# A change to a kernel

A Trainium2 kernel in raw Bass. Each change is traced through the code before it is run; then its result is given, and at the end why.

## The kernel

This version passes the check below.

~~~python
from contextlib import ExitStack
import concourse.bass as bass
from concourse import mybir
F32 = mybir.dt.float32
I32 = mybir.dt.int32
ALU = mybir.AluOpType
ACT = mybir.ActivationFunctionType
def build_tower(nc, dense, ids, tables, w_top1, b_top1, w_top2, b_top2, w_top3, w1, b1, w2, b2, out, gram_rows):
    B, DC = dense.shape
    NF = len(tables)
    K = tables[0].shape[1]
    H = w1.shape[0]
    N1, N2 = w_top1.shape[1], w_top2.shape[1]
    P = 128
    Q = P // K
    BT = P // Q
    UB = BT // 2
    TILES = B // P
    C1, C2 = N1 // P, N2 // P
    GA, GT = 8, 10
    T0 = 2 * GA
    assert NF == 2 * GA + GT and K == 32 and H == P
    def n_pairs(n):
        return n * (n + 1) // 2
    R_AA, R_UU = 0, n_pairs(GA)
    R_TT = 2 * n_pairs(GA)
    R_ONE = R_TT + n_pairs(GT)
    R1 = R_ONE + 1
    assert R1 == P
    N_AU = GA * GA
    R2 = N_AU + T0
    RS = R1 + R2
    L1, L2 = 1 + NF, GT + 1
    QS = NF + 2
    X_T = R1
    X_AU = X_T + T0 * GT
    RW = X_AU + N_AU
    NC2 = GT // 2
    NV = NF + NC2
    G0 = 7 * T0
    G1 = N_AU + 3 * T0
    assert RW <= 512 and 2 * N_AU == P and (GT - 7) * T0 == G1 - N_AU
    WA, WT = GA // 2 - 1, GT // 2 - 1
    S_U = GA + WA
    S_T = 2 * S_U
    SLOTS = S_T + GT + WT
    UNITS = 4
    with ExitStack() as ctx:
        def sb(name, shape, dt=F32):
            return ctx.enter_context(nc.sbuf_tensor(name, shape, dt))
        def ps(name):
            return ctx.enter_context(nc.psum_tensor(name, [P, 512], F32))
        def sem(name):
            return ctx.enter_context(nc.semaphore(name))
        early = sb("early", [P, NF * NF + 2 * NF * H])
        w1_raw = early[:, 0:NF * NF]
        w2_raw = early[:, NF * NF:NF * NF + NF * H]
        w2_t = early[:, NF * NF + NF * H:]
        m1 = early[:, 0:L1 * P]
        m2 = early[:, L1 * P:(L1 + NC2) * P]
        ms = early[:, (L1 + NC2) * P:(L1 + NC2 + GT) * P]
        assert (L1 + NC2 + GT) * P <= NF * NF + 2 * NF * H
        pairs = sb("pairs", [P, UNITS, UB, RS])
        block_e = sb("block_e", [P, UNITS, UB, Q, QS])
        cin = sb("cin", [P, NF * RW])[:]
        cross = sb("cross", [P, GT * N_AU])[:]
        w1_sym = sb("w1_sym", [P, RW])[:]
        gw_rows = sb("gw_rows", [P, G0 + G1])[:]
        cubic_w = sb("cubic_w", [P, NV, H])
        gram_w = sb("gram_w", [P, 3, H])
        gram = sb("gram", [P, 2, P])
        rows_e = sb("rows_e", [P, 2, NF * K])
        emb_t = sb("emb_t", [P, SLOTS, BT])
        wt1 = sb("wt1", [P, 3, N1])
        wt2 = sb("wt2", [P, C1, N2])
        wt3 = sb("wt3", [P, C2])
        dense_rows = sb("dense_rows", [P, TILES, DC])
        dense_t = sb("dense_t", [P, B])
        z_sb = sb("z_sb", [P, 2, P])
        h1_sb = sb("h1_sb", [P, C1, P])
        h2_sb = sb("h2_sb", [P, C2, P])
        y_all = sb("y_all", [1, B])
        ids_all = sb("ids_all", [P, TILES, NF], I32)
        ident = sb("ident", [P, P])
        bias1 = sb("bias1", [P, C1])
        bias2 = sb("bias2", [P, C2])
        bias_in = sb("bias_in", [P, 2])
        bias_z = sb("bias_z", [P, 1])
        ring = [ps(f"ring{i}") for i in range(4)]
        z2_bank, z1_bank = ps("z2_bank"), ps("z1_bank")
        h2_bank = ps("h2_bank")
        emb_p = ps("emb_p")
        def view(base, off, *dims):
            return bass.AP(base.tensor, base.offset + off, [list(base.ap[0])] + [list(d) for d in dims])
        pairs_flat = [pairs[:, u].rearrange("p b r -> p (b r)") for u in range(UNITS)]
        block_flat = [block_e[:, u].rearrange("p b q f -> p (b q f)") for u in range(UNITS)]
        emb = emb_t[:].rearrange("p s b -> p (s b)")
        ids_in, w1_in, w2_in, b_in = sem("ids_in"), sem("w1_in"), sem("w2_in"), sem("b_in")
        dense_in, mlp_in = sem("dense_in"), sem("mlp_in")
        gathered = [[sem(f"gathered_{part}{slot}") for part in ("au", "t")] for slot in range(2)]
        gram_out, gram_in, y_out = sem("gram_out"), sem("gram_in"), sem("y_out")
        ident0, ident_ready = sem("ident0"), sem("ident_ready")
        zeroed, init_ready, padded = sem("zeroed"), sem("init_ready"), sem("padded")
        w1_ready, gw_ready, bias_ready = sem("w1_ready"), sem("gw_ready"), sem("bias_ready")
        fold1, fold2 = sem("fold1"), sem("fold2")
        emb_ready, pairs_ready = sem("emb_ready"), sem("pairs_ready")
        ring_full, z_full, h2_full, y_full = sem("ring_full"), sem("z_full"), sem("h2_full"), sem("y_full")
        drained, diag_ready = sem("drained"), sem("diag_ready")
        z_ready, h2_ready, y_ready = sem("z_ready"), sem("h2_ready"), sem("y_ready")
        F_DENSE = 0
        F_W2T = F_DENSE + 2
        F_GW = F_W2T + -(-NF // 4)
        F_CIN = F_GW + 1
        F_M0 = F_CIN + NF
        HALF = 6
        F_CW = F_M0 + 2 * HALF
        F_T1 = F_CW + -(-NV // 4)
        PER_TILE = 2 * HALF + C1
        def half_fill(k, h):
            if k == 0:
                return F_M0 + h * HALF
            first = F_T1 + (k - 1) * PER_TILE
            return first + C1 + h * HALF if k == TILES - 1 else first + h * (HALF + C1)
        def layer1_fill(k):
            return F_T1 + k * PER_TILE + (HALF if k < TILES - 2 else 0)
        def half_end(k, h):
            return half_fill(k, h) + HALF
        PLAN = [(1, 0, 4), (1, 4, 4), (2, 0, 8), (1, 8, 4), (1, 12, 4), (2, 8, 8)]
        assert len(PLAN) == HALF
        EMB_AU, EMB = 5, 8
        MADE_AU, MADE_H0, MADE = 14, 20, 26
        N_INIT = Q + 1
        N_W1, N_GW = 21, 3
        N_FOLD1, N_FOLD2 = 35, 31
        WARM_UP = 24
        def rotations(n, d):
            if d == 0:
                return [(0, n, 0)]
            if 2 * d == n:
                return [(0, d, 0)]
            return [(0, n - d, 0), (n - d, d, n)]
        def batch(k):
            return slice(k * P, (k + 1) * P)
        def diagonal(source, at, u, h, q, c0, n):
            lanes = slice(q * K, (q + 1) * K)
            return (view(block_flat[u][lanes], q * QS + 1 + c0, [Q * QS, UB], [1, n]),
                    view(source[lanes], at * BT + h * UB, [1, UB], [BT, n]))
        block = ctx.enter_context(nc.Block())
        @block.sync
        def _(sp):
            sp.dma_start(ids_all[:], ids.rearrange("(t p) f -> p t f", p=P)).then_inc(ids_in, 16)
            sp.dma_start(w1_raw, w1.rearrange("h i j -> h (i j)")).then_inc(w1_in, 16)
            sp.dma_start(w2_raw, w2.rearrange("h i l -> h (i l)")).then_inc(w2_in, 16)
            sp.dma_start(bias_in[:, 0:1], b1.rearrange("(h a) -> h a", a=1)).then_inc(b_in, 16)
            sp.dma_start(bias_in[:, 1:2], b2.rearrange("(h a) -> h a", a=1)).then_inc(b_in, 16)
            sp.dma_start(wt1[:, 0:2, :], w_top1[0:2 * P, :].rearrange("(c p) n -> p c n", p=P)).then_inc(mlp_in, 16)
            sp.wait_ge(padded, 2)
            sp.dma_start(wt1[0:DC, 2, :], w_top1[2 * P:2 * P + DC, :]).then_inc(mlp_in, 16)
            sp.dma_start(wt2[:], w_top2.rearrange("(c p) n -> p c n", p=P)).then_inc(mlp_in, 16)
            with nc.allow_non_contiguous_dma(reason="small vectors onto the partitions"):
                sp.dma_start(wt3[:], w_top3.rearrange("(c p) a -> p (c a)", p=P)).then_inc(mlp_in, 16)
                sp.dma_start(bias1[:], b_top1.rearrange("(c p) -> p c", p=P)).then_inc(mlp_in, 16)
                sp.dma_start(bias2[:], b_top2.rearrange("(c p) -> p c", p=P)).then_inc(mlp_in, 16)
            rows = gram_rows.rearrange("i l b -> (i l) b")
            singles = rows[0:GT * T0, :].rearrange("(t s) b -> s t b", s=T0)
            for k in range(TILES):
                sp.wait_ge(drained, half_end(k, 1))
                sp.dma_start(singles, ms[N_AU:R2].rearrange("p (t b) -> p t b", b=P)).then_inc(gram_out, 16)
                sp.wait_ge(gram_out, k * 16 + 16)
                sp.dma_start(gram[0:G0, 0, :], rows[0:G0, :]).then_inc(gram_in, 16)
                sp.dma_start(gram[N_AU:G1, 1, :], rows[G0:GT * T0, :]).then_inc(gram_in, 16)
            sp.wait_ge(y_ready, TILES)
            sp.dma_start(out.rearrange("b a -> a b"), y_all[:]).then_inc(y_out, 16)
            sp.wait_ge(y_out, 16)
        @block.gpsimd
        def _(pool):
            nc.gpsimd.memset(ident[:], 0.0).then_inc(ident0, 1)
            pool.wait_ge(ident0, 1)
            nc.gpsimd.affine_select(out=ident[:], in_=ident[:], pattern=[[-1, P]], compare_op=ALU.not_equal,
                                    fill=1.0, base=0, channel_multiplier=1).then_inc(ident_ready, 1)
            pool.wait_ge(ids_in, 16)
            for k in range(TILES):
                for f in range(NF):
                    if k >= 2 and f == 0:
                        pool.wait_ge(emb_ready, (k - 2) * EMB + EMB_AU)
                    if k >= 2 and f == T0:
                        pool.wait_ge(emb_ready, (k - 2) * EMB + EMB)
                    nc.gpsimd.indirect_dma_start(
                        out=rows_e[:, k % 2, f * K:(f + 1) * K], out_offset=None, in_=tables[f],
                        in_offset=bass.IndirectOffsetOnAxis(ap=ids_all[:, k, f:f + 1], axis=0),
                    ).then_inc(gathered[k % 2][0 if f < T0 else 1], 16)
        @block.vector
        def _(dve):
            def add(dst, a, b, signal):
                nc.vector.tensor_tensor(dst, a, b, ALU.add).then_inc(signal, 1)
            def copy(dst, src, signal):
                nc.vector.tensor_copy(dst, src).then_inc(signal, 1)
            nc.vector.memset(wt1[:, 2, :], 0.0).then_inc(padded, 1)
            nc.vector.memset(dense_t[:], 0.0).then_inc(padded, 1)
            for u in range(UNITS):
                nc.vector.memset(block_e[:, u], 0.0).then_inc(zeroed, 1)
            dve.wait_ge(zeroed, UNITS)
            blocks = block_e[:].rearrange("p u b q f -> p (u b q f)")
            for q in range(Q):
                nc.vector.memset(view(blocks[q * K:(q + 1) * K], q * QS, [Q * QS, UNITS * UB], [QS - 1, 2]),
                                 1.0).then_inc(init_ready, 1)
            all_pairs = pairs[:].rearrange("p u b r -> p (u b r)")
            nc.vector.memset(view(all_pairs, R_ONE, [RS, UNITS * UB]), 1.0).then_inc(init_ready, 1)
            dve.wait_ge(w1_in, 16)
            dve.wait_ge(b_in, 32)
            for groups, n, f0, at in ((2, GA, 0, R_AA), (1, GT, T0, R_TT)):
                own, step = [GA * (NF + 1), groups], [n_pairs(n), groups]
                copy(view(w1_sym, at, step, [1, n]), view(w1_raw, f0 * (NF + 1), own, [NF + 1, n]), w1_ready)
                for d in range(1, n // 2 + 1):
                    for i, m, wrap in rotations(n, d):
                        a, b = f0 + i, f0 + i + d - wrap
                        add(view(w1_sym, at + d * n + i, step, [1, m]),
                            view(w1_raw, a * NF + b, own, [NF + 1, m]),
                            view(w1_raw, b * NF + a, own, [NF + 1, m]), w1_ready)
            copy(view(w1_sym, R_ONE, [1, 1]), bias_in[:, 0:1], w1_ready)
            add(view(w1_sym, X_T, [GT, T0], [1, GT]), view(w1_raw, T0, [NF, T0], [1, GT]),
                view(w1_raw, T0 * NF, [1, T0], [NF, GT]), w1_ready)
            add(view(w1_sym, X_AU, [GA, GA], [1, GA]), view(w1_raw, GA, [NF, GA], [1, GA]),
                view(w1_raw, GA * NF, [1, GA], [NF, GA]), w1_ready)
            nc.vector.tensor_scalar(bias_z[:], bias_in[:, 1:2], float(K), None, ALU.mult).then_inc(bias_ready, 1)
            dve.wait_ge(w1_ready, N_W1)
            copy(view(gw_rows, 0, [T0, 7], [1, T0]), view(w1_sym, X_T, [1, 7], [GT, T0]), gw_ready)
            copy(view(gw_rows, G0, [1, N_AU]), view(w1_sym, X_AU, [1, N_AU]), gw_ready)
            copy(view(gw_rows, G0 + N_AU, [T0, GT - 7], [1, T0]),
                 view(w1_sym, X_T + 7, [1, GT - 7], [GT, T0]), gw_ready)
            folds = [(R_AA, GA, 0, 2, T0, GT, X_T, GT, 1),
                     (R_AA, GA, 0, 1, GA, GA, X_AU, GA, 1),
                     (R_UU, GA, GA, 1, 0, GA, X_AU, 1, GA),
                     (R_TT, GT, T0, 1, 0, T0, X_T, 1, GT)]
            def fold(term, signal):
                for row, n, f0, groups, l0, nl, x0, xi, xl in folds:
                    for d in range(term, n // 2 + 1):
                        for i, m, wrap in rotations(n, d):
                            j = i + d - wrap
                            of, with_ = (i, j) if term == 0 else (j, i)
                            dst = view(cin, l0 * RW + row + d * n + i, [n_pairs(n), groups], [RW, nl], [1, m])
                            src = view(cin, (f0 + of) * RW + x0 + with_ * xi,
                                       [GA * (RW + xi), groups], [xl, nl], [RW + xi, m])
                            add(dst, dst, src, signal)
                cells = view(cross, 0, [N_AU, GT], [GA, GA], [1, GA])
                if term == 0:
                    add(cells, view(cin, T0 * RW + X_AU, [RW, GT], [GA, GA], [1, GA]),
                        view(cin, GA * RW + X_T, [1, GT], [GT, GA], [RW, GA]), signal)
                else:
                    add(cells, cells, view(cin, X_T + GA * GT, [1, GT], [RW, GA], [GT, GA]), signal)
            def transposed(k, dst, f, n):
                nc.vector.transpose(dst, rows_e[:, k % 2, f * K:(f + n) * K]).then_inc(emb_ready, 1)
            def slots(s, n):
                return view(emb, s * BT, [1, n * BT])
            def product(u, at, a, b, *dims):
                dst = view(pairs_flat[u], at, [RS, UB], *[[d, n] for d, _, _, n in dims])
                in0 = view(emb_p[:], a, [1, UB], *[[x * BT, n] for _, x, _, n in dims])
                in1 = view(emb, b, [1, UB], *[[y * BT, n] for _, _, y, n in dims])
                nc.vector.tensor_tensor(dst, in0, in1, ALU.mult).then_inc(pairs_ready, 1)
            def make_au(k):
                dve.wait_ge(gathered[k % 2][0], (k // 2 + 1) * 16 * T0)
                if k:
                    dve.wait_ge(pairs_ready, k * MADE)
                    dve.wait_ge(diag_ready, k * Q)
                transposed(k, slots(0, GA), 0, GA)
                transposed(k, slots(S_U, GA), GA, GA)
                transposed(k, emb_p[:, 0:T0 * BT], 0, T0)
                transposed(k, slots(GA, WA), 0, WA)
                transposed(k, slots(S_U + GA, WA), GA, WA)
                dve.wait_ge(emb_ready, k * EMB + EMB_AU)
                for h in range(2):
                    u = k % 2 * 2 + h
                    if k >= 2:
                        dve.wait_ge(ring_full, half_end(k - 2, h))
                    for g, (row, slot) in enumerate(((R_AA, 0), (R_UU, S_U))):
                        product(u, row, g * GA * BT + h * UB, slot * BT + h * UB, (GA, 0, 1, GA // 2), (1, 1, 1, GA))
                    dst = view(pairs_flat[u], R_AA + GA // 2 * GA, [RS, UB], [n_pairs(GA), 2], [1, GA // 2])
                    nc.vector.tensor_tensor(
                        dst, view(emb_p[:], h * UB, [1, UB], [GA * BT, 2], [BT, GA // 2]),
                        view(emb, GA // 2 * BT + h * UB, [1, UB], [S_U * BT, 2], [BT, GA // 2]),
                        ALU.mult).then_inc(pairs_ready, 1)
                    product(u, R1, h * UB, S_U * BT + h * UB, (GA, 1, 0, GA), (1, 0, 1, GA))
                    copy(view(pairs_flat[u], R1 + N_AU, [RS, UB], [1, T0]),
                         view(emb_p[:], h * UB, [1, UB], [BT, T0]), pairs_ready)
                for q in range(Q):
                    copy(*diagonal(emb_p, 0, k % 2 * 2 + 1, 1, q, 0, T0), pairs_ready)
            def make_t(k):
                dve.wait_ge(gathered[k % 2][1], (k // 2 + 1) * 16 * GT)
                transposed(k, slots(S_T, GT), T0, GT)
                transposed(k, slots(S_T + GT, WT), T0, WT)
                dve.wait_ge(pairs_ready, k * MADE + MADE_AU)
                transposed(k, emb_p[:, 0:GT * BT], T0, GT)
                dve.wait_ge(emb_ready, k * EMB + EMB)
                for h in range(2):
                    u = k % 2 * 2 + h
                    product(u, R_TT, h * UB, S_T * BT + h * UB, (GT, 0, 1, GT // 2), (1, 1, 1, GT))
                    half = GT // 2
                    product(u, R_TT + half * GT, h * UB, (S_T + half) * BT + h * UB, (1, 1, 1, half))
                    for q in range(Q):
                        copy(*diagonal(emb_p, 0, u, h, q, T0, GT), pairs_ready)
            dve.wait_ge(init_ready, N_INIT)
            make_au(0)
            dve.wait_ge(drained, F_M0)
            fold(0, fold1)
            make_t(0)
            dve.wait_ge(fold1, N_FOLD1)
            fold(1, fold2)
            for k in range(1, TILES):
                make_au(k)
                make_t(k)
        @block.tensor
        def _(pe):
            pe.wait_ge(ident_ready, 1)
            for _ in range(WARM_UP):
                nc.tensor.matmul(ring[3][:, 0:P], ident[:], ident[:], start=True, stop=True)
            pe.wait_ge(dense_in, 16)
            for c in range(2):
                for t in range(4):
                    mm = nc.tensor.transpose(ring[c][0:DC, t * P:(t + 1) * P], dense_rows[:, c * 4 + t, :], ident[:])
                mm.then_inc(ring_full, 1)
            def ring_bank(n):
                if n >= 4:
                    pe.wait_ge(drained, n - 3)
                return ring[n % 4]
            pe.wait_ge(w2_in, 16)
            w2v = w2_raw.rearrange("h (i l) -> h i l", l=NF)
            for n in range(F_W2T, F_GW):
                bank = ring_bank(n)
                for c, f in enumerate(range((n - F_W2T) * 4, min((n - F_W2T) * 4 + 4, NF))):
                    mm = nc.tensor.transpose(bank[:, c * H:(c + 1) * H], w2v[:, :, f], ident[:])
                mm.then_inc(ring_full, 1)
            pe.wait_ge(gw_ready, N_GW)
            bank = ring_bank(F_GW)
            nc.tensor.transpose(bank[:, 0:H], w1_sym[:, 0:R1], ident[:])
            nc.tensor.transpose(bank[0:G0, H:2 * H], gw_rows[:, 0:G0], ident[:])
            nc.tensor.transpose(bank[0:G1, 2 * H:3 * H], gw_rows[:, G0:G0 + G1], ident[:]).then_inc(ring_full, 1)
            pe.wait_ge(drained, F_GW)
            for f in range(NF):
                bank = ring_bank(F_CIN + f)
                nc.tensor.matmul(bank[:, 0:RW], w2_t[:, f * H:(f + 1) * H], w1_sym,
                                 start=True, stop=True).then_inc(ring_full, 1)
            def moments(k, h):
                u = k % 2 * 2 + h
                if h == 0:
                    pe.wait_ge(diag_ready, k * Q + Q)
                pe.wait_ge(pairs_ready, k * MADE + (MADE, MADE_H0)[h == 0])
                for s, (stationary, b0, nb) in enumerate(PLAN):
                    bank = ring_bank(half_fill(k, h) + s)
                    r0, rows, f0, cols = (0, R1, 0, L1) if stationary == 1 else (R1, R2, 1 + T0, L2)
                    for b in range(b0, b0 + nb):
                        to = (b - b0) * Q * cols
                        mm = nc.tensor.matmul(bank[0:rows, to:to + Q * cols], pairs[:, u, b, r0:r0 + rows],
                                              view(block_flat[u], b * Q * QS + f0, [QS, Q], [1, cols]),
                                              start=True, stop=True)
                    mm.then_inc(ring_full, 1)
            def cubic_weights():
                pe.wait_ge(fold2, N_FOLD2)
                for n in range(F_CW, F_T1):
                    bank = ring_bank(n)
                    for c, v in enumerate(range((n - F_CW) * 4, min((n - F_CW) * 4 + 4, NV))):
                        rows = cin[:, v * RW:v * RW + R1] if v < NF else cross[:, (v - NF) * P:(v - NF + 1) * P]
                        mm = nc.tensor.transpose(bank[:, c * H:(c + 1) * H], rows, ident[:])
                    mm.then_inc(ring_full, 1)
            def sums(k):
                pe.wait_ge(drained, F_T1 if k == 0 else half_end(k, 1))
                for v in range(NV):
                    rhs = m1[:, (1 + v) * P:(2 + v) * P] if v < NF else m2[:, (v - NF) * P:(v - NF + 1) * P]
                    mm = nc.tensor.matmul(z2_bank[:, 0:P], cubic_w[:, v, :], rhs, start=(v == 0), stop=(v == NV - 1))
                mm.then_inc(z_full, 1)
                nc.tensor.matmul(z1_bank[:, 0:P], gram_w[:, 0, :], m1[:, 0:P], start=True, stop=False)
                pe.wait_ge(gram_in, k * 32 + 32)
                nc.tensor.matmul(z1_bank[:, 0:P], gram_w[0:G0, 1, :], gram[0:G0, 0, :], start=False, stop=False)
                nc.tensor.matmul(z1_bank[:, 0:P], gram_w[0:G1, 2, :], gram[0:G1, 1, :],
                                 start=False, stop=True).then_inc(z_full, 1)
            def layer1(k):
                for m in range(C1):
                    bank = ring_bank(layer1_fill(k) + m)
                    cols = slice(m * P, (m + 1) * P)
                    nc.tensor.matmul(bank[:, 0:P], wt1[:, 2, cols], dense_t[:, batch(k)], start=True, stop=False)
                    pe.wait_ge(z_ready, k * 2 + 1)
                    nc.tensor.matmul(bank[:, 0:P], wt1[:, 1, cols], z_sb[:, 1, :], start=False, stop=False)
                    pe.wait_ge(z_ready, k * 2 + 2)
                    nc.tensor.matmul(bank[:, 0:P], wt1[:, 0, cols], z_sb[:, 0, :],
                                     start=False, stop=True).then_inc(ring_full, 1)
            def layer2(k):
                for m in range(C2):
                    for c in range(C1):
                        if m == 0:
                            pe.wait_ge(drained, layer1_fill(k) + c + 1)
                        mm = nc.tensor.matmul(h2_bank[:, m * P:(m + 1) * P], wt2[:, c, m * P:(m + 1) * P],
                                              h1_sb[:, c, :], start=(c == 0), stop=(c == C1 - 1))
                mm.then_inc(h2_full, 1)
            def layer3(k):
                pe.wait_ge(h2_ready, k * C2 + C2)
                for c in range(C2):
                    mm = nc.tensor.matmul(h2_bank[0:1, C2 * P:(C2 + 1) * P], wt3[:, c:c + 1], h2_sb[:, c, :],
                                          start=(c == 0), stop=(c == C2 - 1))
                mm.then_inc(y_full, 1)
            pe.wait_ge(init_ready, N_INIT)
            moments(0, 0)
            moments(0, 1)
            cubic_weights()
            sums(0)
            pe.wait_ge(mlp_in, 16 * 6)
            for k in range(1, TILES - 1):
                moments(k, 0)
                layer1(k - 1)
                moments(k, 1)
                layer2(k - 1)
                sums(k)
                layer3(k - 1)
            for k in (TILES - 2, TILES - 1):
                if k == TILES - 1:
                    moments(k, 0)
                    moments(k, 1)
                    sums(k)
                layer1(k)
                layer2(k)
                layer3(k)
        @block.scalar
        def _(act):
            act.dma_start(dense_rows[:], dense.rearrange("(t p) c -> p t c", p=P)).then_inc(dense_in, 16)
            def drain(n, dst, rows, cols):
                act.wait_ge(ring_full, n + 1)
                nc.scalar.activation(dst, ring[n % 4][0:rows, 0:cols], ACT.Copy).then_inc(drained, 1)
            act.wait_ge(padded, 2)
            for c in range(2):
                drain(F_DENSE + c, dense_t[0:DC, c * 4 * P:(c + 1) * 4 * P], DC, 4 * P)
            for n in range(F_W2T, F_GW):
                at = (n - F_W2T) * 4 * H
                cols = min(4 * H, NF * H - at)
                drain(n, w2_t[:, at:at + cols], P, cols)
            act.wait_ge(ring_full, F_GW + 1)
            nc.scalar.activation(gram_w[:, 0, :], ring[F_GW % 4][:, 0:H], ACT.Copy)
            nc.scalar.activation(gram_w[0:G0, 1:3, :].rearrange("p c h -> p (c h)"), ring[F_GW % 4][0:G0, H:3 * H],
                                 ACT.Copy).then_inc(drained, 1)
            for f in range(NF):
                drain(F_CIN + f, cin[:, f * RW:(f + 1) * RW], P, RW)
            def first_diagonal(k):
                act.wait_ge(emb_ready, k * EMB + 2)
                for q in range(Q):
                    lanes = slice(q * K, (q + 1) * K)
                    nc.scalar.activation(
                        view(block_flat[k % 2 * 2][lanes], q * QS + 1, [Q * QS, UB], [GA, 2], [1, GA]),
                        view(emb[lanes], 0, [1, UB], [S_U * BT, 2], [BT, GA]), ACT.Copy).then_inc(diag_ready, 1)
            def moments(k, h):
                for s, (stationary, b0, nb) in enumerate(PLAN):
                    n = half_fill(k, h) + s
                    bank = ring[n % 4]
                    act.wait_ge(ring_full, n + 1)
                    at = h * UB + b0
                    to, blocks = [BT, Q], [1, nb]
                    if stationary == 1:
                        nc.scalar.activation(view(m1, at, to, [P, L1], blocks),
                                             view(bank[:], 0, [L1, Q], [1, L1], [Q * L1, nb]),
                                             ACT.Copy).then_inc(drained, 1)
                        continue
                    low = slice(0, N_AU)
                    for odd in range(2):
                        nc.scalar.activation(view(m2[odd * N_AU:(odd + 1) * N_AU], at, to, [P, NC2], blocks),
                                             view(bank[low], odd, [L2, Q], [2, NC2], [Q * L2, nb]), ACT.Copy)
                    nc.scalar.activation(view(gram[low].rearrange("p c b -> p (c b)"), P + at, to, blocks),
                                         view(bank[low], GT, [L2, Q], [Q * L2, nb]), ACT.Copy)
                    nc.scalar.activation(view(ms[N_AU:R2], at, to, [P, GT], blocks),
                                         view(bank[N_AU:R2], 0, [L2, Q], [1, GT], [Q * L2, nb]),
                                         ACT.Copy).then_inc(drained, 1)
            def sums(k):
                act.wait_ge(z_full, k * 2 + 1)
                nc.scalar.activation(z_sb[:, 1, :], z2_bank[:, 0:P], ACT.Identity, bias=bias_z[:]).then_inc(z_ready, 1)
                act.wait_ge(z_full, k * 2 + 2)
                nc.scalar.activation(z_sb[:, 0, :], z1_bank[:, 0:P], ACT.Copy).then_inc(z_ready, 1)
            def layer1(k):
                for m in range(C1):
                    n = layer1_fill(k) + m
                    act.wait_ge(ring_full, n + 1)
                    nc.scalar.activation(h1_sb[:, m, :], ring[n % 4][:, 0:P], ACT.Relu,
                                         bias=bias1[:, m:m + 1]).then_inc(drained, 1)
            def layer2(k):
                act.wait_ge(h2_full, k + 1)
                for m in range(C2):
                    nc.scalar.activation(h2_sb[:, m, :], h2_bank[:, m * P:(m + 1) * P], ACT.Relu,
                                         bias=bias2[:, m:m + 1]).then_inc(h2_ready, 1)
            def layer3(k):
                act.wait_ge(y_full, k + 1)
                nc.scalar.activation(y_all[:, batch(k)], h2_bank[0:1, C2 * P:(C2 + 1) * P],
                                     ACT.Copy).then_inc(y_ready, 1)
            act.wait_ge(init_ready, N_INIT)
            first_diagonal(0)
            moments(0, 0)
            moments(0, 1)
            cw = cubic_w[:].rearrange("p v h -> p (v h)")
            for n in range(F_CW, F_T1):
                at = (n - F_CW) * 4 * H
                cols = min(4 * H, NV * H - at)
                drain(n, cw[:, at:at + cols], P, cols)
            act.wait_ge(bias_ready, 1)
            act.wait_ge(mlp_in, 16 * 6)
            for k in range(1, TILES - 1):
                first_diagonal(k)
                sums(k - 1)
                if k >= 2:
                    layer3(k - 2)
                moments(k, 0)
                layer1(k - 1)
                moments(k, 1)
                layer2(k - 1)
            first_diagonal(TILES - 1)
            for k in (TILES - 2, TILES - 1):
                sums(k)
                if k == TILES - 2:
                    layer3(k - 1)
                layer1(k)
                layer2(k)
                layer3(k)
                if k == TILES - 2:
                    moments(k + 1, 0)
                    moments(k + 1, 1)
_TABLES = [f"tbl_{f}" for f in range(26)]
_INS = ["dense_ctx", "ids"] + _TABLES + ["W_top1", "b_top1", "W_top2", "b_top2", "W_top3",
                                         "L0_rec_W1", "L0_rec_b1", "L0_rec_W2", "L0_rec_b2"]
def kernel(**inputs):
    import numpy as _np
    import concourse.bacc as _bacc
    from concourse import mybir as _mybir
    from concourse.bass_utils import run_bass_kernel_spmd as _run
    nc = _bacc.Bacc("TRN2", target_bir_lowering=False, num_devices=1)
    arrays, aps = {}, {}
    for name in _INS:
        a = _np.ascontiguousarray(inputs[name])
        arrays[f"in_{name}_dram"] = a
        aps[name] = nc.dram_tensor(f"in_{name}_dram", a.shape, _mybir.dt.from_np(a.dtype), kind="ExternalInput").ap()
    out = nc.dram_tensor("out_0_dram", (inputs["dense_ctx"].shape[0], 1), _mybir.dt.float32, kind="ExternalOutput").ap()
    gram_rows = nc.dram_tensor("gram_rows", (13, 26, 128), _mybir.dt.float32, kind="Internal").ap()
    build_tower(nc, aps["dense_ctx"], aps["ids"], [aps[t] for t in _TABLES], aps["W_top1"], aps["b_top1"],
                aps["W_top2"], aps["b_top2"], aps["W_top3"], aps["L0_rec_W1"], aps["L0_rec_b1"],
                aps["L0_rec_W2"], aps["L0_rec_b2"], out, gram_rows)
    r = _run(nc, [arrays], core_ids=[0])
    return r.results[0]["out_0_dram"]
~~~

## The check

Each version is built for the chip and then run in the instruction-level simulator with its race detector on. The run must end, and the outputs must be finite and agree with the reference within bounds. A version can fail by a data race, a semaphore race, a deadlock, NaN or inf, wrong values, a read of memory that it has not written, or a refusal by the build. The simulator fills memory that was never written with NaN and refuses most reads of bytes that still belong to an earlier tile. The race detector takes semaphore waits and drains, with what follows from them, as order. Queue order serves between TensorE's matmuls and transposes, except in the row-tile case below; on another engine it does not order a compute instruction's write after an earlier compute instruction's read, whatever the distance. It also counts as data races, when nothing orders them, two engines on one PSUM bank and 32-partition quadrant, reads included; two matmuls from different row tiles of one tiling mode into one bank and quadrant; and two Pool instructions in which different Q7 cores both read or both write the same 16 partitions, the cores being counted from each operand's start partition. A wait on an engine's compute instruction covers its earlier compute instructions. Most reads of SBUF or PSUM bytes last written under another tensor's name are refused, padding included.

## Change 1, to the kernel above

~~~diff
--- before.py
+++ after.py
@@ -3,8 +3,10 @@
 from concourse import mybir
 F32 = mybir.dt.float32
 I32 = mybir.dt.int32
+BF16 = mybir.dt.bfloat16
 ALU = mybir.AluOpType
 ACT = mybir.ActivationFunctionType
+AXIS = mybir.AxisListType
 def build_tower(nc, dense, ids, tables, w_top1, b_top1, w_top2, b_top2, w_top3, w1, b1, w2, b2, out, gram_rows):
     B, DC = dense.shape
     NF = len(tables)
@@ -20,6 +22,12 @@
     GA, GT = 8, 10
     T0 = 2 * GA
     assert NF == 2 * GA + GT and K == 32 and H == P
+    RUNS = [(17, 1), (21, 3)]
+    PICKED = [f + 2 * i for f, n in RUNS for i in range(n)]
+    NX, CH, PARTS = len(PICKED), 8, 3
+    XP = tables[PICKED[0]].shape[0] // CH
+    assert all(tables[f].shape[0] == XP * CH for f in PICKED) and XP <= P
+    GATHERED_T = [f for f in range(T0, NF) if f not in PICKED]
     def n_pairs(n):
         return n * (n + 1) // 2
     R_AA, R_UU = 0, n_pairs(GA)
@@ -52,17 +60,31 @@
             return ctx.enter_context(nc.psum_tensor(name, [P, 512], F32))
         def sem(name):
             return ctx.enter_context(nc.semaphore(name))
-        early = sb("early", [P, NF * NF + 2 * NF * H])
+        early = sb("early", [P, (1 + NF + GT // 2 + GT) * P + NX * CH * P // 2])
         w1_raw = early[:, 0:NF * NF]
         w2_raw = early[:, NF * NF:NF * NF + NF * H]
-        w2_t = early[:, NF * NF + NF * H:]
+        w2_t = early[:, NF * NF + NF * H:NF * NF + 2 * NF * H]
         m1 = early[:, 0:L1 * P]
         m2 = early[:, L1 * P:(L1 + NC2) * P]
         ms = early[:, (L1 + NC2) * P:(L1 + NC2 + GT) * P]
-        assert (L1 + NC2 + GT) * P <= NF * NF + 2 * NF * H
+        hot_at = (L1 + NC2 + GT) * P
+        hot_rest = early[0:XP, hot_at:hot_at + NX * CH * P // 2].bitcast(BF16)
+        assert hot_at + NX * CH * P // 2 >= NF * NF + 2 * NF * H
         pairs = sb("pairs", [P, UNITS, UB, RS])
+        odd = pairs[:, UNITS // 2:].rearrange("p u b r -> p (u b r)")
+        raw, left = odd[0:XP, 0:NX * CH * K], odd[0:XP, NX * CH * K:2 * NX * CH * K]
+        ids_first = odd[0:XP, 2 * NX * CH * K:2 * NX * CH * K + 2 * NX * P]
+        hot_first_at = 2 * NX * CH * K + 2 * NX * P
+        hot_first = odd[0:XP, hot_first_at:hot_first_at + NX * CH * P // 2].bitcast(BF16)
+        assert hot_first_at + NX * CH * P // 2 <= UNITS // 2 * UB * RS
+        parts = sb("parts", [XP, NX * CH, PARTS * K], BF16)
+        row_i = sb("row_i", [XP, CH], I32)
+        row_f = sb("row_f", [XP, CH])
+        ids_f = sb("ids_f", [P, NX, TILES])
+        ids_t = sb("ids_t", [NX * TILES, P])
         block_e = sb("block_e", [P, UNITS, UB, Q, QS])
         cin = sb("cin", [P, NF * RW])[:]
+        ids_rest = cin[0:XP, 0:(TILES - 2) * NX * P]
         cross = sb("cross", [P, GT * N_AU])[:]
         w1_sym = sb("w1_sym", [P, RW])[:]
         gw_rows = sb("gw_rows", [P, G0 + G1])[:]
@@ -79,7 +101,7 @@
         z_sb = sb("z_sb", [P, 2, P])
         h1_sb = sb("h1_sb", [P, C1, P])
         h2_sb = sb("h2_sb", [P, C2, P])
-        y_all = sb("y_all", [1, B])
+        y_sb = sb("y_sb", [1, 2, P])
         ids_all = sb("ids_all", [P, TILES, NF], I32)
         ident = sb("ident", [P, P])
         bias1 = sb("bias1", [P, C1])
@@ -87,7 +109,8 @@
         bias_in = sb("bias_in", [P, 2])
         bias_z = sb("bias_z", [P, 1])
         ring = [ps(f"ring{i}") for i in range(4)]
-        z2_bank, z1_bank = ps("z2_bank"), ps("z1_bank")
+        z_bank, hot_p = ps("z_bank"), ps("hot_p")
+        z2_bank, z1_bank = z_bank[:, 0:P], z_bank[:, P:2 * P]
         h2_bank = ps("h2_bank")
         emb_p = ps("emb_p")
         def view(base, off, *dims):
@@ -97,17 +120,21 @@
         emb = emb_t[:].rearrange("p s b -> p (s b)")
         ids_in, w1_in, w2_in, b_in = sem("ids_in"), sem("w1_in"), sem("w2_in"), sem("b_in")
         dense_in, mlp_in = sem("dense_in"), sem("mlp_in")
+        raw_in, ids_out, ids_spread = sem("raw_in"), sem("ids_out"), sem("ids_spread")
         gathered = [[sem(f"gathered_{part}{slot}") for part in ("au", "t")] for slot in range(2)]
         gram_out, gram_in, y_out = sem("gram_out"), sem("gram_in"), sem("y_out")
-        ident0, ident_ready = sem("ident0"), sem("ident_ready")
+        ident0, ident_ready, row_ready = sem("ident0"), sem("ident_ready"), sem("row_ready")
         zeroed, init_ready, padded = sem("zeroed"), sem("init_ready"), sem("padded")
         w1_ready, gw_ready, bias_ready = sem("w1_ready"), sem("gw_ready"), sem("bias_ready")
         fold1, fold2 = sem("fold1"), sem("fold2")
         emb_ready, pairs_ready = sem("emb_ready"), sem("pairs_ready")
+        consts, split, hot_ready, picked = sem("consts"), sem("split"), sem("hot_ready"), sem("picked")
         ring_full, z_full, h2_full, y_full = sem("ring_full"), sem("z_full"), sem("h2_full"), sem("y_full")
+        hot_full = sem("hot_full")
         drained, diag_ready = sem("drained"), sem("diag_ready")
         z_ready, h2_ready, y_ready = sem("z_ready"), sem("h2_ready"), sem("y_ready")
-        F_DENSE = 0
+        F_IDS = 0
+        F_DENSE = F_IDS + 1
         F_W2T = F_DENSE + 2
         F_GW = F_W2T + -(-NF // 4)
         F_CIN = F_GW + 1
@@ -130,9 +157,11 @@
         EMB_AU, EMB = 5, 8
         MADE_AU, MADE_H0, MADE = 14, 20, 26
         N_INIT = Q + 1
+        N_CONSTS = 1 + len(RUNS)
         N_W1, N_GW = 21, 3
         N_FOLD1, N_FOLD2 = 35, 31
-        WARM_UP = 24
+        WARM_UP = (8, 14)
+        N_SPLIT, N_RUNS = 5, len(RUNS)
         def rotations(n, d):
             if d == 0:
                 return [(0, n, 0)]
@@ -161,26 +190,47 @@
                 sp.dma_start(wt3[:], w_top3.rearrange("(c p) a -> p (c a)", p=P)).then_inc(mlp_in, 16)
                 sp.dma_start(bias1[:], b_top1.rearrange("(c p) -> p c", p=P)).then_inc(mlp_in, 16)
                 sp.dma_start(bias2[:], b_top2.rearrange("(c p) -> p c", p=P)).then_inc(mlp_in, 16)
+            for x, f in enumerate(PICKED):
+                sp.dma_start(raw[:, x * CH * K:(x + 1) * CH * K],
+                             tables[f].rearrange("(p c) k -> p (c k)", c=CH)).then_inc(raw_in, 16)
             rows = gram_rows.rearrange("i l b -> (i l) b")
+            ids_rows = rows[GT * T0:GT * T0 + NX * TILES, :]
+            sp.wait_ge(drained, F_IDS + 1)
+            sp.dma_start(ids_rows, ids_t[:]).then_inc(ids_out, 16)
+            sp.wait_ge(ids_out, 16)
+            def spread_ids(k, dst):
+                src = bass.AP(ids_rows.tensor, ids_rows.offset + k * P, [[0, XP], [TILES * P, NX], [1, P]])
+                sp.dma_start(dst.rearrange("p (x s) -> p x s", s=P), src).then_inc(ids_spread, 16)
+            for k in range(2):
+                spread_ids(k, ids_first[:, k * NX * P:(k + 1) * NX * P])
             singles = rows[0:GT * T0, :].rearrange("(t s) b -> s t b", s=T0)
+            def store(k):
+                sp.wait_ge(y_ready, k + 1)
+                sp.dma_start(out[batch(k), :].rearrange("b a -> a b"), y_sb[:, k % 2, :]).then_inc(y_out, 16)
             for k in range(TILES):
                 sp.wait_ge(drained, half_end(k, 1))
                 sp.dma_start(singles, ms[N_AU:R2].rearrange("p (t b) -> p t b", b=P)).then_inc(gram_out, 16)
                 sp.wait_ge(gram_out, k * 16 + 16)
                 sp.dma_start(gram[0:G0, 0, :], rows[0:G0, :]).then_inc(gram_in, 16)
                 sp.dma_start(gram[N_AU:G1, 1, :], rows[G0:GT * T0, :]).then_inc(gram_in, 16)
-            sp.wait_ge(y_ready, TILES)
-            sp.dma_start(out.rearrange("b a -> a b"), y_all[:]).then_inc(y_out, 16)
-            sp.wait_ge(y_out, 16)
+                if k == 0:
+                    sp.wait_ge(drained, F_T1)
+                    for j in range(2, TILES):
+                        spread_ids(j, ids_rest[:, (j - 2) * NX * P:(j - 1) * NX * P])
+                if k:
+                    store(k - 1)
+            store(TILES - 1)
+            sp.wait_ge(y_out, TILES * 16)
         @block.gpsimd
         def _(pool):
             nc.gpsimd.memset(ident[:], 0.0).then_inc(ident0, 1)
             pool.wait_ge(ident0, 1)
             nc.gpsimd.affine_select(out=ident[:], in_=ident[:], pattern=[[-1, P]], compare_op=ALU.not_equal,
                                     fill=1.0, base=0, channel_multiplier=1).then_inc(ident_ready, 1)
+            nc.gpsimd.iota(row_i[:], pattern=[[1, CH]], base=0, channel_multiplier=CH).then_inc(row_ready, 1)
             pool.wait_ge(ids_in, 16)
             for k in range(TILES):
-                for f in range(NF):
+                for f in [*range(T0), *GATHERED_T]:
                     if k >= 2 and f == 0:
                         pool.wait_ge(emb_ready, (k - 2) * EMB + EMB_AU)
                     if k >= 2 and f == T0:
@@ -199,13 +249,25 @@
             nc.vector.memset(dense_t[:], 0.0).then_inc(padded, 1)
             for u in range(UNITS):
                 nc.vector.memset(block_e[:, u], 0.0).then_inc(zeroed, 1)
+                if u == 0:
+                    dve.wait_ge(ids_in, 16)
+                    x = 0
+                    for f, n in RUNS:
+                        copy(ids_f[:, x:x + n, :], view(ids_all[:].rearrange("p t f -> p (t f)"), f, [2, n], [NF, TILES]),
+                             consts)
+                        x += n
+                    dve.wait_ge(row_ready, 1)
+                    copy(row_f[:], row_i[:], consts)
             dve.wait_ge(zeroed, UNITS)
             blocks = block_e[:].rearrange("p u b q f -> p (u b q f)")
             for q in range(Q):
                 nc.vector.memset(view(blocks[q * K:(q + 1) * K], q * QS, [Q * QS, UNITS * UB], [QS - 1, 2]),
                                  1.0).then_inc(init_ready, 1)
             all_pairs = pairs[:].rearrange("p u b r -> p (u b r)")
-            nc.vector.memset(view(all_pairs, R_ONE, [RS, UNITS * UB]), 1.0).then_inc(init_ready, 1)
+            def ones_row(tile):
+                at = tile * 2 * UB * RS + R_ONE
+                nc.vector.memset(view(all_pairs, at, [RS, 2 * UB]), 1.0).then_inc(init_ready, 1)
+            ones_row(0)
             dve.wait_ge(w1_in, 16)
             dve.wait_ge(b_in, 32)
             for groups, n, f0, at in ((2, GA, 0, R_AA), (1, GT, T0, R_TT)):
@@ -248,6 +310,38 @@
                         view(cin, GA * RW + X_T, [1, GT], [GT, GA], [RW, GA]), signal)
                 else:
                     add(cells, cells, view(cin, X_T + GA * GT, [1, GT], [RW, GA], [GT, GA]), signal)
+            def part(j):
+                return parts[:, :, j * K:(j + 1) * K]
+            def split_tables():
+                dve.wait_ge(raw_in, NX * 16)
+                values, rest = (t.rearrange("p (c k) -> p c k", k=K) for t in (raw, left))
+                copy(part(0), values, split)
+                dve.wait_ge(split, 1)
+                nc.vector.tensor_tensor(rest, values, part(0), ALU.subtract).then_inc(split, 1)
+                dve.wait_ge(split, 2)
+                copy(part(1), rest, split)
+                dve.wait_ge(split, 3)
+                nc.vector.tensor_tensor(values, rest, part(1), ALU.subtract).then_inc(split, 1)
+                dve.wait_ge(split, 4)
+                copy(part(2), values, split)
+            def one_hot(k):
+                dve.wait_ge(ids_spread, k * 16 + 16)
+                if k == 0:
+                    dve.wait_ge(consts, N_CONSTS)
+                src, j = (ids_first, k) if k < 2 else (ids_rest, k - 2)
+                dst = hot_rest if k else hot_first
+                for c in range(CH):
+                    nc.vector.tensor_scalar(dst[:, c * NX * P:(c + 1) * NX * P], src[:, j * NX * P:(j + 1) * NX * P],
+                                            row_f[:, c:c + 1], None, ALU.is_equal).then_inc(hot_ready, 1)
+            def add_parts(k):
+                dve.wait_ge(hot_full, k + 1)
+                x = 0
+                for f, n in RUNS:
+                    nc.vector.tensor_reduce(
+                        view(rows_e[:, k % 2, :], f * K, [2 * K, n], [1, K]),
+                        view(hot_p[:], x * PARTS * K, [PARTS * K, n], [1, K], [K, PARTS]),
+                        AXIS.X, ALU.add).then_inc(picked, 1)
+                    x += n
             def transposed(k, dst, f, n):
                 nc.vector.transpose(dst, rows_e[:, k % 2, f * K:(f + n) * K]).then_inc(emb_ready, 1)
             def slots(s, n):
@@ -285,7 +379,8 @@
                 for q in range(Q):
                     copy(*diagonal(emb_p, 0, k % 2 * 2 + 1, 1, q, 0, T0), pairs_ready)
             def make_t(k):
-                dve.wait_ge(gathered[k % 2][1], (k // 2 + 1) * 16 * GT)
+                dve.wait_ge(gathered[k % 2][1], (k // 2 + 1) * 16 * len(GATHERED_T))
+                dve.wait_ge(picked, (k + 1) * N_RUNS)
                 transposed(k, slots(S_T, GT), T0, GT)
                 transposed(k, slots(S_T + GT, WT), T0, WT)
                 dve.wait_ge(pairs_ready, k * MADE + MADE_AU)
@@ -299,24 +394,37 @@
                     for q in range(Q):
                         copy(*diagonal(emb_p, 0, u, h, q, T0, GT), pairs_ready)
             dve.wait_ge(init_ready, N_INIT)
+            split_tables()
+            one_hot(0)
             make_au(0)
             dve.wait_ge(drained, F_M0)
             fold(0, fold1)
+            add_parts(0)
             make_t(0)
             dve.wait_ge(fold1, N_FOLD1)
             fold(1, fold2)
             for k in range(1, TILES):
+                one_hot(k)
+                if k == 1:
+                    ones_row(1)
                 make_au(k)
+                add_parts(k)
                 make_t(k)
         @block.tensor
         def _(pe):
             pe.wait_ge(ident_ready, 1)
-            for _ in range(WARM_UP):
+            for _ in range(WARM_UP[0]):
+                nc.tensor.matmul(ring[3][:, 0:P], ident[:], ident[:], start=True, stop=True)
+            pe.wait_ge(consts, N_CONSTS)
+            nc.tensor.transpose(ring[F_IDS][0:NX * TILES, 0:P], ids_f[:].rearrange("p x t -> p (x t)"),
+                                ident[:]).then_inc(ring_full, 1)
+            for _ in range(WARM_UP[1]):
                 nc.tensor.matmul(ring[3][:, 0:P], ident[:], ident[:], start=True, stop=True)
             pe.wait_ge(dense_in, 16)
             for c in range(2):
                 for t in range(4):
-                    mm = nc.tensor.transpose(ring[c][0:DC, t * P:(t + 1) * P], dense_rows[:, c * 4 + t, :], ident[:])
+                    mm = nc.tensor.transpose(ring[F_DENSE + c][0:DC, t * P:(t + 1) * P], dense_rows[:, c * 4 + t, :],
+                                             ident[:])
                 mm.then_inc(ring_full, 1)
             def ring_bank(n):
                 if n >= 4:
@@ -339,6 +447,19 @@
                 bank = ring_bank(F_CIN + f)
                 nc.tensor.matmul(bank[:, 0:RW], w2_t[:, f * H:(f + 1) * H], w1_sym,
                                  start=True, stop=True).then_inc(ring_full, 1)
+            def pick_rows(k):
+                if k == 0:
+                    pe.wait_ge(split, N_SPLIT)
+                pe.wait_ge(hot_ready, (k + 1) * CH)
+                if k:
+                    pe.wait_ge(picked, k * N_RUNS)
+                hot = hot_rest if k else hot_first
+                for x in range(NX):
+                    for c in range(CH):
+                        mm = nc.tensor.matmul(hot_p[:, x * PARTS * K:(x + 1) * PARTS * K],
+                                              hot[:, (c * NX + x) * P:(c * NX + x + 1) * P], parts[:, x * CH + c, :],
+                                              start=(c == 0), stop=(c == CH - 1))
+                mm.then_inc(hot_full, 1)
             def moments(k, h):
                 u = k % 2 * 2 + h
                 if h == 0:
@@ -366,7 +487,6 @@
                 for v in range(NV):
                     rhs = m1[:, (1 + v) * P:(2 + v) * P] if v < NF else m2[:, (v - NF) * P:(v - NF + 1) * P]
                     mm = nc.tensor.matmul(z2_bank[:, 0:P], cubic_w[:, v, :], rhs, start=(v == 0), stop=(v == NV - 1))
-                mm.then_inc(z_full, 1)
                 nc.tensor.matmul(z1_bank[:, 0:P], gram_w[:, 0, :], m1[:, 0:P], start=True, stop=False)
                 pe.wait_ge(gram_in, k * 32 + 32)
                 nc.tensor.matmul(z1_bank[:, 0:P], gram_w[0:G0, 1, :], gram[0:G0, 0, :], start=False, stop=False)
@@ -396,17 +516,21 @@
                     mm = nc.tensor.matmul(h2_bank[0:1, C2 * P:(C2 + 1) * P], wt3[:, c:c + 1], h2_sb[:, c, :],
                                           start=(c == 0), stop=(c == C2 - 1))
                 mm.then_inc(y_full, 1)
+            pick_rows(0)
             pe.wait_ge(init_ready, N_INIT)
             moments(0, 0)
             moments(0, 1)
             cubic_weights()
             sums(0)
+            pick_rows(1)
+            pe.wait_ge(init_ready, N_INIT + 1)
             pe.wait_ge(mlp_in, 16 * 6)
             for k in range(1, TILES - 1):
                 moments(k, 0)
                 layer1(k - 1)
                 moments(k, 1)
                 layer2(k - 1)
+                pick_rows(k + 1)
                 sums(k)
                 layer3(k - 1)
             for k in (TILES - 2, TILES - 1):
@@ -423,6 +547,7 @@
             def drain(n, dst, rows, cols):
                 act.wait_ge(ring_full, n + 1)
                 nc.scalar.activation(dst, ring[n % 4][0:rows, 0:cols], ACT.Copy).then_inc(drained, 1)
+            drain(F_IDS, ids_t[:], NX * TILES, P)
             act.wait_ge(padded, 2)
             for c in range(2):
                 drain(F_DENSE + c, dense_t[0:DC, c * 4 * P:(c + 1) * 4 * P], DC, 4 * P)
@@ -465,9 +590,8 @@
                                          view(bank[N_AU:R2], 0, [L2, Q], [1, GT], [Q * L2, nb]),
                                          ACT.Copy).then_inc(drained, 1)
             def sums(k):
-                act.wait_ge(z_full, k * 2 + 1)
+                act.wait_ge(z_full, k + 1)
                 nc.scalar.activation(z_sb[:, 1, :], z2_bank[:, 0:P], ACT.Identity, bias=bias_z[:]).then_inc(z_ready, 1)
-                act.wait_ge(z_full, k * 2 + 2)
                 nc.scalar.activation(z_sb[:, 0, :], z1_bank[:, 0:P], ACT.Copy).then_inc(z_ready, 1)
             def layer1(k):
                 for m in range(C1):
@@ -482,7 +606,9 @@
                                          bias=bias2[:, m:m + 1]).then_inc(h2_ready, 1)
             def layer3(k):
                 act.wait_ge(y_full, k + 1)
-                nc.scalar.activation(y_all[:, batch(k)], h2_bank[0:1, C2 * P:(C2 + 1) * P],
+                if k >= 2:
+                    act.wait_ge(y_out, (k - 1) * 16)
+                nc.scalar.activation(y_sb[:, k % 2, :], h2_bank[0:1, C2 * P:(C2 + 1) * P],
                                      ACT.Copy).then_inc(y_ready, 1)
             act.wait_ge(init_ready, N_INIT)
             first_diagonal(0)
~~~

### Trace

**Step 1. The hunks in order.**
- Names: `BF16`, `AXIS`, `RUNS`, `PICKED` = [17, 21, 23, 25], NX=4, CH=8, PARTS=3, XP = table rows / 8, and `GATHERED_T` of 6 tables.
- `early` grows and `hot_rest` is laid over its tail. Units 2 and 3 of `pairs` get the aliases `raw`, `left`, `ids_first`, `hot_first`. `parts`, `row_i`, `row_f`, `ids_f`, `ids_t` are new; `ids_rest` lies over `cin`.
- `y_all` becomes `y_sb` with two slots. z1 and z2 share `z_bank`; `hot_p` takes the freed bank.
- New semaphores; `F_IDS` shifts the ring numbering by one; `WARM_UP` is split in two.
- SP: table loads, the id round trip through `gram_rows`, broadcasts on `ids_spread`, a store per tile on `y_out`.
- Pool: an `iota`, and fewer gathers.
- DVE: `ids_f`/`row_f` copies, `ones_row` per tile, `split_tables`, `one_hot`, `add_parts`, and new waits in `make_t`.
- PE: an id transpose, `pick_rows`, one `z_full` increment per tile.
- ACT: the `F_IDS` drain, `sums` waits on `z_full` k+1, `layer3` waits on `y_out`.

**Step 2. Sizes.** The odd half of `pairs` holds 2·16·208 = 6656 words. `raw` is 0..1024, `left` 1024..2048, `ids_first` 2048..3072, `hot_first` 3072..5120. `early` is 42·128 + 2048 = 7424 words, at least 7332. `gram_rows` has 338 rows and 160+32 = 192 are used. N1, N2 and DC are not printed, so no SBUF total can be formed; known growth is 368+6144+64+640 bytes less 3072, about 4 KiB. PSUM remains eight banks; `hot_p` uses 4·96 = 384 of 512 columns.

**Step 3. Id path.** Does the ring renumbering hold? `ring[F_IDS]` is bank 0, and the dense fills are 1 and 2. Fill 3 uses bank 3, where the warm-up matmuls ran earlier on PE, in queue order. Fill 4 waits `drained` 1, which is the `F_IDS` drain. SP waits `drained` 1, stores `ids_t`, waits `ids_out` 16, then broadcasts. `ids_f` is [128, 32], fully written by two copies; with `row_f` that makes `N_CONSTS` = 3, which PE awaits. Closed by `pe.wait_ge(consts, N_CONSTS)`.

**Step 4. `ids_spread`.** Tiles 0 and 1 are broadcast back to back on one semaphore, and DVE waits 16 for tile 0. Could tile 1's increments meet it? The Trainium skill's DMA page says that two DMAs in flight on one semaphore can fill each other's count. The same shape recurs for j = 2..7, and on `y_out`, where `layer3(2)` waits 16 while stores 0 and 1 may both be out. All these DMAs run on the one SP queue with increments of 16. Whether the check counts same-queue DMAs as different increments is not settled by the printed lines. This remains a possible semaphore race.

**Step 5. `split_tables`.** Writes and reads alternate on `raw` and `left`. The second `values` write waits `split` 3, which covers both earlier reads of `raw`; each other read waits its producer. `split` ends at 5 = `N_SPLIT`, awaited by PE. The bf16 parts come from fp32 remainders, so three of them carry about 24 bits, and one-hot products add exactly in fp32 PSUM. No fault.

**Step 6. `one_hot` and `pick_rows`.** Trip 0 writes `hot_first`; `hot_ready` reaches 8, which PE awaits. Trip 1 writes `hot_rest`, over `w2_t`. DVE passed `drained >= F_M0`, after every `w2_t` matmul. Trip 4 rewrites `hot_rest`: `add_parts(3)` waited `hot_full` 4, so PE's reads are over. `hot_p` is rewritten only after `picked` reaches k·2, and DVE reads it only after `hot_full`. `ids_rest` over `cin` is filled after `drained >= F_T1`, when the cubic transposes are done. The reads follow order that a line states.

**Step 7. `add_parts` into `rows_e`.** Slot k%2 was last read by DVE transposes of tile k-2. By then DVE has waited `emb_ready` past tile k-2, so that write follows those reads. `picked` (k+1)·2 then gates the transposes. The Pool gathers write other columns.

**Step 8. `z_bank`.** z1's start clears bits over z2's columns, but z2's group has ended. ACT reads only after `z_full` k+1, and `sums(k+1)` on PE follows `layer1(k)`, which waited `z_ready` 2k+2. No concurrent access to the bank.

**Step 9. Deadlock.** For k=0 SP issues the gram loads before waiting `F_T1`; ACT drains the cubic fills before `sums(0)`. For k up to `TILES` - 2, `store(k-1)` needs `layer3(k-1)`, which PE issues after `sums(k)`, whose gram loads SP has already issued. `layer3(2)` on ACT waits for store 0, issued in SP's trip 1. No cycle.

**Step 10. `ones_row(1)`.** The DVE loop at k=1 runs:
`one_hot(k)`
`if k == 1: ones_row(1)`
`make_au(k)`.
What does `ones_row(1)` overwrite? It starts at 2·16·208 + 127 in `all_pairs`, so inside the odd half it writes words 127 + 208·n for n = 0..31, on all 128 partitions. `one_hot(1)` takes `src, j = ids_first, 1`, which is words 2048+512 = 2560 to 3071 on partitions 0..XP-1. For n = 12 the memset writes word 2623, and for n = 13 word 2831: both lie in that range.

Is there a wait between? The eight `tensor_scalar` calls increment `hot_ready`, but DVE never waits on `hot_ready`; only PE does. `one_hot` waits at its start alone, and `ones_row` contains no wait. The memset therefore follows the last read directly in the DVE queue, and the check does not let queue order there place a write after an earlier read. The overlap is a race on every schedule.

**Step 11. Neighbours of that write.** The `raw`/`left` bytes are settled by `split` and later waits. `hot_first` reads by PE ended at `hot_full` 1, awaited in `add_parts(0)`. The later products of `make_au(1)`, which also overwrite `ids_first`, come after `dve.wait_ge(emb_ready, k * EMB + EMB_AU)`, and that wait covers the earlier `one_hot(1)`. Only `ones_row(1)` stands before such a wait.

**Step 12. Weighing.** The unordered write of `ones_row(1)` over the ids that `one_hot(1)` reads is certain from the stated rule. The shared counts on `ids_spread` and `y_out` come earlier in time but depend on how same-queue DMAs are treated. The forecast is a data race, with a semaphore race as the second possibility.

Verdict before the run: it fails with a data race (chance of passing: 8 in 100).

### Result

The version failed with a semaphore race.

~~~text
SemaphoreRace: DVE (I-745) waits for semaphore $108 ids_spread >= 16, which can be met by SP (I-71) (incremented it to 16) and also by SP (I-72) (incremented it to 32): on hardware the wait may pass after either.
~~~

## Trying a fix

Step 4 found it: DVE's `ids_spread` >= 16 counts either of SP's I-71 and I-72, tiles 0 and 1. Waits for whole batches, 32 and then `TILES` * 16, cure it. The same slip on `y_out` needs ordered stores; step 10's overwrite needs a `hot_ready` wait.

~~~diff
--- before.py
+++ after.py
@@ -207,4 +207,6 @@
             def store(k):
                 sp.wait_ge(y_ready, k + 1)
+                if k:
+                    sp.wait_ge(y_out, k * 16)
                 sp.dma_start(out[batch(k), :].rearrange("b a -> a b"), y_sb[:, k % 2, :]).then_inc(y_out, 16)
             for k in range(TILES):
@@ -326,5 +328,5 @@
                 copy(part(2), values, split)
             def one_hot(k):
-                dve.wait_ge(ids_spread, k * 16 + 16)
+                dve.wait_ge(ids_spread, 16 * (2 if k < 2 else TILES))
                 if k == 0:
                     dve.wait_ge(consts, N_CONSTS)
@@ -407,4 +409,5 @@
                 one_hot(k)
                 if k == 1:
+                    dve.wait_ge(hot_ready, 2 * CH)
                     ones_row(1)
                 make_au(k)
~~~

Tile 2's broadcast follows `drained` >= `F_T1`, hence DVE's first wait for 32; tiles 2 to 7 are issued together and awaited at 128. Each store follows its predecessor's completion, so `layer3` counts a definite store. The wait for 16 on `hot_ready` orders `ones_row(1)` after the id reads. No new wait closes a cycle. A fault elsewhere, masked by the first message, is the remaining risk. Chance of passing: 85 in 100.

The patched version passed the check.

The pass confirms the three hunks together; the `y_out` and `hot_ready` hunks had no run of their own, and the patched version was not run on a chip. The patch cures the fault. It gives up some overlap: `one_hot(0)` now awaits tile 1's broadcast too, `one_hot(2)` awaits all six later ones, and each store awaits the one before it.

## Why change 1 failed

The deciding rule is in the Trainium skill's DMA page: a DMA's 16 arrives in parts from engines that finish independently, and completion is not FIFO per issuing engine. Where a wait counts a DMA's increment, an increment that it did not count is safe only when ordered after the wait or after the increments counted. Before the change neither semaphore had an intermediate wait: `ids_spread` did not exist and `y_out` had one store.

A chip can be harmed: the code lets `one_hot(0)` compare ids not yet landed. How often is not run; `split_tables()` standing before the wait may hide it.

The trace in hindsight. Step 4 quoted the right pair and the DMA page, then closed with "not settled by the printed lines". The page denies completion order within a queue, and the check lists a semaphore race as a failure. Step 12 then ranked it below `ones_row(1)`, although the wait in `one_hot(0)` comes first. Step 12 is also wrong to put `y_out` earlier in time: its first wait stands in `layer3(2)`, which needs tile 2's products, and DVE makes those after `ones_row(1)`.

Step 10's race is sound under the check's rule that queue order does not put a write after an earlier read, but no run reported it. Its count is short: n = 14 (word 3039) also lies in 2560 to 3071. The patched version puts `dve.wait_ge(hot_ready, 2 * CH)` before `ones_row(1)`.

The `y_out` doubt of step 4 was also well founded: SP issues store 1 without having waited on `y_out` for store 0. The patched version makes SP wait `y_out, k * 16` before it issues store k.

To carry over. When a change starts several DMAs on one semaphore, check each intermediate wait: the increments of a later DMA can meet it, even from the same queue, unless they are ordered after that wait or after the increments that it counts. A wait between the DMAs on something else, such as `y_ready` before each store, does not by itself give that order. Rank such a fault by where its wait stands in the program.
